# A change to a kernel

A Trainium2 kernel in raw Bass. Each change is traced through the code before it is run; then its result is given, and at the end why.

## The inputs

The reference program's inputs, by name, type and shape:

~~~text
L0_attn_hidden: float32 [8, 1024, 128]
L0_attn_w_norm_in: float32 [128]
L0_attn_w_in_proj: float32 [128, 1544]
L0_attn_conv_w: float32 [256, 1, 4]
L0_attn_conv_b: float32 [256]
L0_attn_w_dt: float32 [8, 256]
L0_attn_b_dt: float32 [256]
L0_attn_A_log: float32 [8]
L0_attn_D: float32 [8]
L0_attn_w_norm_out: float32 [256]
L0_attn_w_out_proj: float32 [256, 128]
L0_ffn_Wg: float32 [128, 8]
L0_ffn_W1: float32 [8, 128, 256]
L0_ffn_b1: float32 [8, 256]
L0_ffn_W2: float32 [8, 256, 128]
L0_ffn_b2: float32 [8, 128]
~~~

## The kernel

This version passes the check below. Parts that the changes do not touch are left out, as marked.

~~~python
from contextlib import ExitStack
import numpy as np
import concourse.bass as bass
from concourse import mybir
ALU = mybir.AluOpType
ACT = mybir.ActivationFunctionType
F32 = mybir.dt.float32
F32R = mybir.dt.float32r
BF16 = mybir.dt.bfloat16
I32 = mybir.dt.int32
AX = mybir.AxisListType.X
P = 128
BATCH, SEQ, D = 8, 1024, 128
TOK = BATCH * SEQ
TILES = TOK // P
TG = 4
# ... lines 17 to 23 left out
NB = DI // P
# ... lines 25 to 48 left out
class Signal:
    def __init__(self, nc, name, per):
        self.sem, self.per = nc.alloc_semaphore(name), per
    def of(self, idx, k=None):
        return idx * self.per + (self.per if k is None else k)
# ... lines 54 to 83 left out
def build(nc, hidden, w_norm_in, w_in, conv_w, conv_b, w_dt, b_dt, a_log, d_skip, w_norm_out, w_out,
# ... lines 85 to 88 left out
    banks = [nc.alloc_psum_tensor(f"bank{i}", [P, 512], F32) for i in range(8)]
# ... lines 90 to 121 left out
def attention(nc, buffers, xall, banks, hidden, w_norm_in, w_in, conv_w, conv_b, w_dt, b_dt, a_log,
# ... lines 123 to 129 left out
    PE, DVE, SE, PL = nc.tensor, nc.vector, nc.scalar, nc.gpsimd
    ident = keep("ident", [P, P])
# ... lines 132 to 141 left out
    wo = keep("wo", [P, NB, D])
# ... lines 143 to 271 left out
    xtok_ready = sig("xtok_ready")
# ... lines 273 to 275 left out
    xw_ready = sig("xw_ready", 2)
# ... lines 277 to 313 left out
    def fr_uses(f, g):
# ... lines 315 to 318 left out
        def made(key):
            return ((key,), emptied[key][0], f, emptied[key][1]) if f is not None else None
        seq = []
        for i in range(TG):
            seq += [made(key) for key in SOON[i]]
            if g is not None:
                seq.append((("xtr", i), xtok_ready, g * TG + i, 1))
            seq += [made(key) for key in LATE[i][0:2]]
            if g is not None:
# ... lines 328 to 345 left out
    class Front:
        def __init__(self, g, f, before, seq=None):
            self.seq, self.before = seq or fr_uses(f, g), before
            self.at = {u[0]: n for n, u in enumerate(self.seq) if u}
        def bank(self, *key):
            return banks[self.at[key] % 2]
        def free(self, eng, *key):
            both = self.before + self.seq
            n = len(self.before) + self.at[key] - 2
            while n >= 0 and both[n] is None:
# ... lines 356 to 391 left out
    def pool_identity(pl):
        for n, least in enumerate((LN_EPS * RMS_EPS, LN_EPS, RMS_EPS)):
            PL.memset(eps[:, n:n + 1], least).then_inc(const_step.sem, 1)
        PL.memset(ident[:], 0.0).then_inc(const_step.sem, 1)
        pl.wait_ge(const_step.sem, 4)
        PL.affine_select(out=ident[:], in_=ident[:], compare_op=ALU.not_equal, fill=1.0, base=0,
# ... lines 398 to 463 left out
    def dve_prepare_small(dve):
        dve.wait_ge(v_loaded, V_LOADS)
        for n in range(NB):
            DVE.tensor_scalar(wo[:, n, :], wo_raw[:, n, :], wn_out[:, n:n + 1], None, ALU.mult
# ... lines 468 to 474 left out
    def pe_prepare(pe):
        pe.wait_ge(const_step.sem, CONST_IDENT)
        pe.wait_ge(w_loaded, W_LOADS)
        PE.transpose(banks[7][0:NH, 0:P], wraw[:, O_DT:PROJ], ident[:]).then_inc(prep_pe.sem, 1)
        pe.wait_ge(prep.sem, 2)
        PE.matmul(banks[6][:, 0:DI], wdt_in_t, wdt_rows, start=True, stop=True).then_inc(prep_pe.sem, 1)
# ... lines 481 to 528 left out
    def pe_front(pe, f, par, fr, key):
        bank = fr.bank(key)
        fr.free(pe, key)
        if key == "h":
            pe.wait_ge(h_ready.sem, h_ready.of(f))
            for i in range(TG):
                mm = PE.transpose(bank[:, col(i)], h[:, i, :], ident[:])
        elif key == "a":
# ... lines 537 to 541 left out
            for k, term in enumerate((dtv, dta)):
                for n in range(NB):
                    for i in range(TG):
                        mm = PE.matmul(bank[i * HROWS:(i + 1) * HROWS, 0:P], hsum[:, n, :], term[:, n, col(i)],
                                       start=k + n == 0, stop=k + n == NB, skip_group_check=True)
        else:
# ... lines 548 to 553 left out
            PE.matmul(bank[:], whi[:, w], thi[:], start=True, stop=False)
            PE.matmul(bank[:], whi[:, w], tlo[:], start=False, stop=False)
            mm = PE.matmul(bank[:], wlo[:, w], thi[:], start=False, stop=True)
# ... lines 557 to 559 left out
    def act_front(act, f, par, fr, key):
        if key == "h":
# ... lines 562 to 564 left out
            SE.activation(thi[:], fr.bank("h")[:], ACT.Copy).then_inc(thi_ready.sem, 1)
        if key in ("dt0", "dt1"):
# ... lines 567 to 570 left out
            SE.activation(dta[:, n, :], fr.bank(key)[:], ACT.Abs, bias=bdt[:, n:n + 1]).then_inc(dta_ready.sem, 1)
        if key in ("x0", "x1"):
# ... lines 573 to 579 left out
            SE.activation(xraw[:, par, n, KC - 1:], fr.bank(key)[:], ACT.Copy).then_inc(xraw_ready.sem, 1)
        if key in ("b0", "b1", "b2", "b3"):
# ... lines 582 to 586 left out
            SE.activation(bt[par][:, j, :], fr.bank(key)[:], ACT.Copy).then_inc(bt_ready.sem, 1)
        if key in ("c0", "c2", "c3"):
# ... lines 589 to 591 left out
            SE.copy(ct[par][:, int(key[1]), :], fr.bank(key)[:]).then_inc(cta_ready.sem, 1)
        if key in ("z0", "z1"):
# ... lines 594 to 597 left out
            SE.activation(zt[par][:, n, :], fr.bank(key)[:], ACT.Copy).then_inc(z_ready.sem, 1)
# ... lines 599 to 643 left out
                DVE.tensor_scalar(xt[par][:, n, :], src, cw[:, n, 0:1], cb[:, n:n + 1], ALU.mult, ALU.add
                                  ).then_inc(conv_step.sem, 1)
            else:
                dve.wait_ge(conv_step.sem, conv_step.of(f, step - NB + 1))
                DVE.scalar_tensor_tensor(out=xt[par][:, n, :], in0=src, scalar=cw[:, n, k:k + 1],
                                         in1=xt[par][:, n, :], op0=ALU.mult, op1=ALU.add
                                         ).then_inc(conv_step.sem, 1)
    def dve_front(dve, f, par, fr, key, seq=0):
        if key == "h":
            dve.wait_ge(thi_ready.sem, thi_ready.of(f))
            if due(f - 1):
                dve.wait_ge(fr_done.sem, fr_done.of(f - 1, 16))
            DVE.tensor_tensor(tlo[:], fr.bank("h")[:], thi[:].bitcast(F32), ALU.subtract).then_inc(tlo_ready.sem, 1)
        if key in ("dt0", "dt1"):
            n = int(key[2])
            dve.wait_ge(dta_ready.sem, dta_ready.of(f, n + 1))
            if n == 0 and due(f - 1):
                dve.wait_ge(fr_done.sem, fdone(f - 1, "a"))
            DVE.tensor_scalar(dtv[:, n, :], fr.bank(key)[:], bdt[:, n:n + 1], 0.0, ALU.add, ALU.max
                              ).then_inc(dtv_ready.sem, 1)
        if key == "a":
            dve.wait_ge(fr_done.sem, fdone(f, "a"))
            if due(f - 1):
                dve.wait_ge(part_ready.sem, part_ready.of(f - 1))
            DVE.tensor_tensor_scan(cs[:], ones[:], fr.bank("a")[:, 0:P], 0.0, ALU.mult, ALU.add
                                   ).then_inc(scan_ready.sem, 1)
        if key == "parts":
            dve.wait_ge(scan_ready.sem, scan_ready.of(f))
            if due(f - 2):
                for i in range(TG):
                    dve.wait_ge(rows_ready[par][i], ROW_COPIES * seq)
            DVE.tensor_copy(csplit[:, par, 0, :], cs[:]).then_inc(part_ready.sem, 1)
            dve.wait_ge(part_ready.sem, part_ready.of(f, 1))
            DVE.tensor_tensor(csplit[:, par, 1, :], cs[:], csplit[:, par, 0, :].bitcast(F32), ALU.subtract
                              ).then_inc(part_ready.sem, 1)
        if key == "c1":
            dve.wait_ge(fr_done.sem, fdone(f, "c1"))
            if due(f - 2):
                dve.wait_ge(yy_done.sem, yy_done.of((f - 2) * TG + TG - 1))
            DVE.tensor_copy(ct[par][:, 1, :], fr.bank("c1")[:]).then_inc(ctd_ready.sem, 1)
        if key == "zheld":
            dve.wait_ge(zsig_step.sem, zsig_step.of(f, 1))
            DVE.tensor_scalar(zsig[par][:], zsig[par][:], EXP_MAX, None, ALU.min).then_inc(zheld.sem, 1)
        if key == "xt":
            dve.wait_ge(xsig_step.sem, xsig_step.of(f))
            DVE.tensor_tensor(xt[par][:], xraw[:, par, :, 0:GT], xt[par][:], ALU.mult).then_inc(xt_ready.sem, 1)
    def pool_history(pl, f, par, first_of_batch):
        if due(f - 2):
            pl.wait_ge(xt_ready.sem, xt_ready.of(f - 2))
        if first_of_batch:
            apart(pl, f)
            PL.memset(xraw[:, par, :, 0:KC - 1], 0.0).then_inc(hist_ready.sem, 1)
        else:
            if due(f - 1):
                pl.wait_ge(xraw_ready.sem, xraw_ready.of(f - 1))
            apart(pl, f)
            PL.tensor_copy(xraw[:, par, :, 0:KC - 1], xraw[:, 1 - par, :, GT:GT + KC - 1]
                           ).then_inc(hist_ready.sem, 1)
    def pe_decays(pe, t, i, g, par, seq):
        c = col(i)
        pe.wait_ge(rows_ready[par][i], ROW_COPIES * (seq + 1))
        apart(pe, t)
        for hf in range(2):
            if due(t - 1):
                pe.wait_ge(m_ready.sem, m_ready.of(t - 1, hf + 1))
            PE.matmul(banks[2 + hf][:], parts[:, par, c], rows[par][:, hf::2, c], start=True,
                      stop=False)
            PE.matmul(banks[2 + hf][:], ident16[:], later[:].rearrange("p (o l) -> p o l", o=1
                                                                       ).to_broadcast([P, HH, P]),
                      start=False, stop=True).then_inc(dd_done.sem, 1)
    def pe_scores(pe, t, i, g, par):
        if i == 0:
            pe.wait_ge(bt_ready.sem, bt_ready.of(g))
            pe.wait_ge(cta_ready.sem, cta_ready.of(g))
            pe.wait_ge(ctd_ready.sem, ctd_ready.of(g))
        if due(t - 1):
            pe.wait_ge(mg_ready.sem, mg_ready.of(t - 1))
        for j in range(NP):
            for q in range(2):
                half = slice(q * NS, (q + 1) * NS)
# ... lines 724 to 734 stand in the diff
        if due(t - 1):
            pe.wait_ge(state_ready.sem, state_ready.of(t - 1))
        for j in range(NP):
            mm = PE.transpose(banks[7][:, col(j)], bt[par][:, j, c], ident[:])
        mm.then_inc(btr_done.sem, 1)
        if due(t - 1):
            pe.wait_ge(y_step.sem, y_step.of(t - 1, 3))
        for n in range(NB):
            PE.matmul(banks[6][:, col(n)], sel_e[:, n, :], parts[:, par, c], start=True, stop=True,
                      skip_group_check=True)
        last = parts[:, par, i * P + P - 1:i * P + P]
        PE.matmul(banks[6][:, DI:DI + NH], last.to_broadcast([P, P]), sel_a[:], start=True, stop=True,
                  skip_group_check=True).then_inc(ee_done.sem, 1)
    def pe_out_tile(pe, t, tp, last=False):
        pe.wait_ge(y4_ready.sem, y4_ready.of(t))
        pe.wait_ge(ysum_ready.sem, ysum_ready.of(t))
        if last:
            pe.wait_ge(state_ready.sem, state_ready.of(t))
        else:
            pe.wait_ge(btok_ready.sem, btok_ready.of(t + 1))
        bank = banks[7]
        for n in range(NB):
            PE.matmul(bank[:, 0:D], y4[:, n, :], wo[:, n, :], start=n == 0, stop=n == NB - 1)
        PE.matmul(bank[:, D:2 * D], ysum[:], ones[:], start=True, stop=True).then_inc(oo_done.sem, 1)
    def pe_y(pe, t, i, g, par, tp, first_tile):
        pe.wait_ge(xtok_ready.sem, xtok_ready.of(t))
        pe.wait_ge(e_ready.sem, e_ready.of(t))
        pe.wait_ge(mg_ready.sem, mg_ready.of(t, 1))
        for slot in range(NH):
            if slot == HH:
                pe.wait_ge(mg_ready.sem, mg_ready.of(t, 2))
            hd = 2 * (slot % HH) + slot // HH
            q, n = hd % 4, hd // 4
            PE.matmul(banks[6][q * HD:(q + 1) * HD, col(n)], xtok[:, hd * HD:(hd + 1) * HD], mg[:, slot, :],
                      start=True, stop=True, skip_group_check=True)
        if due(t - 1):
            pe.wait_ge(state_ready.sem, state_ready.of(t - 1))
        for hd in range(NH):
            q, n = hd % 4, hd // 4
            mm = PE.matmul(banks[6][q * HD:(q + 1) * HD, DI + n * P:DI + (n + 1) * P],
                           state[:, 1 - tp, hd // 2, hd % 2, :], ct[par][:, hd // 2, col(i)],
                           start=True, stop=True, skip_group_check=True)
        mm.then_inc(yy_done.sem, 1)
        pe.wait_ge(btok_ready.sem, btok_ready.of(t))
        pe.wait_ge(xw_ready.sem, xw_ready.of(t))
        if due(t - 1):
            pe.wait_ge(og_ready.sem, og_ready.of(t - 1))
        for j in range(NP):
            mm = PE.matmul(banks[7][:, col(j, 2 * HD)], btok[:, col(j)], xw[:, col(j, 2 * HD)], start=True,
                           stop=True,
                           skip_group_check=True)
        mm.then_inc(ss_done.sem, 1)
    def act_decays(act, t, tp):
        for hf in range(2):
            act.wait_ge(dd_done.sem, dd_done.of(t, hf + 1))
            if hf == 0 and due(t - 1):
                act.wait_ge(mg_ready.sem, mg_ready.of(t - 1))
                act.wait_ge(xw_ready.sem, xw_ready.of(t - 1))
            SE.activation(m[:, hf * HH:(hf + 1) * HH, :], banks[2 + hf][:].rearrange("p (h l) -> p h l", l=P),
                          ACT.Exp).then_inc(m_ready.sem, 1)
    def act_turned(act, t, i, tp, fr):
        act.wait_ge(xtr_done.sem, xtr_done.of(t))
        if due(t - 1):
            act.wait_ge(yy_done.sem, yy_done.of(t - 1))
            act.wait_ge(xw_ready.sem, xw_ready.of(t - 1))
        SE.activation(xtok[:], fr.bank("xtr", i)[:, 0:DI], ACT.Copy).then_inc(xtok_ready.sem, 1)
        act.wait_ge(btr_done.sem, btr_done.of(t))
        if due(t - 1):
            act.wait_ge(ss_done.sem, ss_done.of(t - 1))
        SE.activation(btok[:], banks[7][:], ACT.Copy).then_inc(btok_ready.sem, 1)
        act.wait_ge(ee_done.sem, ee_done.of(t))
        if due(t - 1):
            act.wait_ge(y_step.sem, y_step.of(t - 1))
            act.wait_ge(dec_ready.sem, dec_ready.of(t - 1))
        SE.activation(edec[:], banks[6][:, 0:DI + NH], ACT.Exp).then_inc(e_ready.sem, 1)
    def act_square(act, t, tp):
        act.wait_ge(y4_ready.sem, y4_ready.of(t))
        if due(t - 1):
            act.wait_ge(ysum_ready.sem, ysum_ready.of(t - 1))
        SE.activation(ysq[:], y4[:], ACT.Square).then_inc(ysq_ready.sem, 1)
    def act_out(act, t, i, par, g):
        if i == 0:
            if due(g - 2):
# ... lines 818 to 996 left out
    def pe_wg(pe):
        pe.wait_ge(v_loaded, V_LOADS)
        pe.wait_ge(cleared.sem, 1)
        PE.matmul(banks[5][:, 0:NE], ones[:], wg[:], start=True, stop=True).then_inc(prep_wg.sem, 1)
# ... lines 1001 to 1004 left out
    def pe_route_turn(pe, q, fr):
        pe.wait_ge(x2_ready.sem, x2_ready.of(q))
        fr.free(pe, "turn", q)
        for i in range(TG):
            mm = PE.transpose(fr.bank("turn", q)[:, col(i)], xall[:, q * TG + i, 0:D], ident[:])
        mm.then_inc(x2_turned.sem, 1)
    def act_route_turn(act, q, fr):
# ... lines 1012 to 1014 left out
        SE.activation(x2t, fr.bank("turn", q)[:], ACT.Copy).then_inc(x2t_ready.sem, 1)
    def pe_route_logits(pe, q, fr):
        pe.wait_ge(x2t_ready.sem, x2t_ready.of(q))
        fr.free(pe, "logits", q)
        for i in range(TG):
            mm = PE.matmul(fr.bank("logits", q)[:, i * NE:(i + 1) * NE], x2t[:, col(i)], wgc[:], start=True,
                           stop=True, skip_group_check=True)
# ... lines 1022 to 1028 left out
    def pe_route_places(pe, q, fr):
        pe.wait_ge(route.sem, route.of(q, COUNTED))
        fr.free(pe, "places", q)
        out_ = fr.bank("places", q)[:, 0:NPAIR * TG]
        PE.matmul(out_, before16[:], count16[:, :, 1:TG + 1], start=True, stop=False)
        mm = PE.matmul(out_, ones16[:], total16[:, :, 0:TG], start=False, stop=True)
        if q + 1 in (SPLIT, GROUPS):
            mm = PE.matmul(fr.bank("places", q)[:, NPAIR * TG:NPAIR * TG + NPAIR], ones16[:], total16[:, :, TG],
                           start=True, stop=True, skip_group_check=True)
# ... lines 1038 to 1097 left out
                                 ).then_inc(route.sem, 1)
        dve.wait_ge(route.sem, route.of(q, 13))
        DVE.scalar_tensor_tensor(out=number, in0=product, scalar=0.5, in1=lower, op0=ALU.mult, op1=ALU.add
                                 ).then_inc(route.sem, 1)
        if due(q - 1):
            dve.wait_ge(pos_done.sem, pos_done.of(q - 1))
        DVE.tensor_copy(count16[:, :, 0:1], total16[:, :, TG:TG + 1]).then_inc(route.sem, 1)
        dve.wait_ge(route.sem, route.of(q, 14))
        DVE.tensor_tensor(marks, pair_number[:].rearrange("p (o e) -> p o e", o=1).to_broadcast([P, TG, NPAIR]),
                          number.rearrange("p (t o) -> p t o", o=1).to_broadcast([P, TG, NPAIR]), ALU.is_equal
                          ).then_inc(route.sem, 1)
        dve.wait_ge(route.sem, route.of(q, 16))
        DVE.tensor_tensor_scan(total16[:].rearrange("p e t -> p (e t)"), chain16[:].rearrange("p e t -> p (e t)"),
                               count16[:].rearrange("p e t -> p (e t)"), 0.0, ALU.mult, ALU.add
                               ).then_inc(route.sem, 1)
    def dve_route_index(dve, q):
        at = route_bank["places", q][:, 0:NPAIR * TG].rearrange("p (e t) -> p e t", e=NPAIR)
        dve.wait_ge(pos_done.sem, pos_done.of(q))
        if q + 1 in (SPLIT, GROUPS):
            n = half_of(q)
            DVE.tensor_copy(rows_of[:, n, :], route_bank["places", q][:, NPAIR * TG:NPAIR * TG + NPAIR]
                            ).then_inc(rows_counted.sem, 1)
            dve.wait_ge(rows_counted.sem, n + 1)
        DVE.tensor_tensor(spot[:], count16[:, :, 1:TG + 1], at, ALU.mult).then_inc(route.sem, 1)
        dve.wait_ge(route.sem, route.of(q, PLACED))
        DVE.tensor_reduce(place[:], spot[:].rearrange("p e t -> p t e"), AX, ALU.add).then_inc(route.sem, 1)
        dve.wait_ge(route.sem, route.of(q, PLACED + 1))
        DVE.scalar_tensor_tensor(out=row_index[:, group(q)], in0=pair[:, 3, :], scalar=float(BUCKET), in1=place[:],
                                 op0=ALU.mult, op1=ALU.add).then_inc(route.sem, 1)
    def pool_gap(pl, q):
        pl.wait_ge(route.sem, route.of(q))
        if due(q - 1):
            pl.wait_ge(gap_step.sem, gap_step.of(q - 1))
        PL.tensor_tensor(gap[:, 0, :], mtop[:, 0, group(q)], mtop[:, 1, group(q)], ALU.subtract
                         ).then_inc(gap_step.sem, 1)
        PL.tensor_tensor(gap[:, 1, :], rank_of[:, 0, group(q)], rank_of[:, 1, group(q)], ALU.subtract
                         ).then_inc(gap_step.sem, 1)
        pl.wait_ge(gap_step.sem, gap_step.of(q, 2))
        PL.tensor_scalar(gap[:, 2, :], gap[:, 1, :], 1.0, -1.0, ALU.min, ALU.max).then_inc(gap_step.sem, 1)
        pl.wait_ge(gap_step.sem, gap_step.of(q, 3))
        PL.tensor_tensor(gap[:, 3, :], gap[:, 0, :], gap[:, 2, :], ALU.mult).then_inc(gap_step.sem, 1)
        pl.wait_ge(gap_step.sem, gap_step.of(q, 4))
        pl.wait_ge(xscale.sem, xscale.of(q))
        PL.tensor_tensor(gap[:, 1, :], gap[:, 3, :], xall[:, group(q), C_SCALE], ALU.mult).then_inc(gap_step.sem, 1)
        pl.wait_ge(gap_step.sem, gap_step.of(q, 5))
        PL.tensor_scalar(xall[:, group(q), C_UPPER], gap[:, 1, :], 0.0, None, ALU.min).then_inc(gap_step.sem, 1)
        PL.tensor_scalar(xall[:, group(q), C_LOWER], gap[:, 1, :], -1.0, 0.0, ALU.mult, ALU.min
                         ).then_inc(gap_step.sem, 1)
    def pool_scatter(pl, q, i):
        t = q * TG + i
        pl.wait_ge(route.sem, route.of(q))
        pl.wait_ge(xcoef.sem, xcoef.of(q))
        pl.wait_ge(gap_step.sem, gap_step.of(q))
        PL.indirect_dma_start(rows_d, bass.IndirectOffsetOnAxis(row_index[:, t:t + 1], 0), xall[:, t, :], None
                              ).then_inc(scattered[half_of(q)], 16)
    def pool_scatter_group(pl, q):
        pool_gap(pl, q)
        for i in range(TG):
            pool_scatter(pl, q, i)
    SCATTERED = [(b - a) * TG * 16 for a, b in HALVES]
    def run(eng, what, b, u, last, moe=None):
        g = b * GB + u
        dyn = static if isinstance(b, int) else dynamic
        par = u
        ahead = not (last and u == GB - 1)
        f = g + 1 if ahead else None
        prior = fr_uses(g, g - 1 if not (isinstance(g, int) and g == 0) else None)
        if isinstance(g, int) and g == 0:
            prior = [x for x in prior if x]
        fr = Front(g, f, prior)
        norm = not (last)
        for i in range(TG):
            t, tp = g * TG + i, i % 2
            what(eng, t=t, i=i, g=g, f=f, par=par, tp=tp, fr=fr, dyn=dyn, norm=norm, moe=None if ahead else moe, seq=b,
                 end_of_batch=u == GB - 1 and i == TG - 1, begin=isinstance(t, int) and t == 0, fu=(u + 1) % GB)
    def pe_body(pe, t, i, g, f, par, tp, fr, dyn, norm, moe, seq, end_of_batch, begin, fu):
        if f is not None and i == 0:
            pe_front(pe, f, fu, fr, "h")
        pe_decays(pe, t, i, g, par, seq)
        if f is not None and i:
# ... lines 1178 to 1184 stand in the diff
        if not begin:
            pe_out_tile(pe, t - 1, 1 - tp)
        for q in plan("turn", g, i):
            pe_route_turn(pe, q, fr)
        for q in plan("logits", g, i):
            pe_route_logits(pe, q, fr)
        for q in plan("places", g, i):
            pe_route_places(pe, q, fr)
# ... lines 1193 to 1198 stand in the diff
        act_decays(act, t, tp)
        if i == 1 and due(g - 1):
            act_rms(act, g - 1, 1 - par, 1)
        if f is not None and i == 3:
            act_x_sigmoid(act, f, fu, 2)
        if f is not None and i:
            for key in SOON[i]:
                act_front(act, f, fu, fr, key)
        if not begin:
            act_square(act, t - 1, 1 - tp)
        act_turned(act, t, i, tp, fr)
        if i == 0:
            act_z_sigmoid(act, g, par, 2)
        if f is not None and i == 1:
            act_softplus(act, f, 0)
        if f is not None and i == 3:
            act_z_sigmoid(act, f, fu, 0)
        if f is not None:
            for key in LATE[i]:
                act_front(act, f, fu, fr, key)
        if f is not None and i == 2:
            act_x_sigmoid(act, f, fu, 0)
        if not begin:
            act_out(act, t - 1, (i - 1) % TG, par if i else 1 - par, g)
        for q in plan("turn", g, i):
            act_route_turn(act, q, fr)
        if i == 0 and due(g - 1):
            act_rms(act, g - 1, 1 - par, 0)
        for q in plan("scale", g, i):
            act_route_scale(act, q, 0)
        for q in plan("logits", g, i):
            act_route_logits(act, q)
        if f is not None and i == 1:
            act_softplus(act, f, 1)
        if i == 1 and norm:
            act_ln1_scale(act, g + 2)
        for q in plan("scale", g, i):
            act_route_scale(act, q, 1)
        if i == 1 and due(g - 1):
            act_post(act, g - 1, 1 - par)
        if i == 3 and due(g - 1):
            act_ln2(act, g - 1, 0)
        if f is not None and i == 2:
            act_x_sigmoid(act, f, fu, 1)
        if i == 3 and norm:
            act_h(act, g + 2, par, dyn)
        if f is not None and i == 3:
            act_z_sigmoid(act, f, fu, 1)
        if i == 3 and due(g - 1):
            act_ln2(act, g - 1, 1)
    def dve_body(dve, t, i, g, f, par, tp, fr, dyn, norm, moe, seq, end_of_batch, begin, fu):
        has_post = not (isinstance(g, int) and g == 0)
        fseq = seq if fu else seq + 1
        if f is not None and i == 0:
            dve_front(dve, f, fu, fr, "h")
        if f is not None and i == 1:
            dve_front(dve, f, fu, fr, "dt0")
            dve_front(dve, f, fu, fr, "dt1")
            dve_conv(dve, f, fu, range(0, 2))
        if f is not None and i == 2:
            dve_conv(dve, f, fu, range(5, 9))
        if f is not None and i == 3:
            dve_front(dve, f, fu, fr, "a")
            dve_front(dve, f, fu, fr, "c1")
        dve_scores(dve, t, tp)
        if i == 0 and norm:
            dve_stats(dve, g + 2, dyn)
        if i == 0 and has_post and not (isinstance(g, int) and g == 1):
            dve_post2(dve, g - 2, dyn)
        if f is not None and i == 1:
            dve_conv(dve, f, fu, range(2, 5))
        if i == 2 and has_post:
            dve_post1(dve, g - 1, 1 - par, dyn)
            dve_post1_stats(dve, g - 1)
        if f is not None and i == 3:
            dve_front(dve, f, fu, fr, "parts", fseq)
            dve_front(dve, f, fu, fr, "zheld")
            dve_front(dve, f, fu, fr, "xt")
        for q in plan("stats", g, i):
            dve_route_stats(dve, q)
# ... lines 1279 to 1288 left out
    def pool_body(pl, t, i, g, f, par, tp, fr, dyn, norm, moe, seq, end_of_batch, begin, fu):
        pool_tile(pl, t, i, g, par, tp, begin)
        if i == 0:
            if f is not None:
# ... lines 1293 to 1311 left out
    def tensor_program(pe, moe):
        pe_prepare(pe)
        fr = Front(None, 0, [])
# ... lines 1315 to 1324 left out
        pe_out_tile(pe, T_LAST, T_LAST % 2, last=True)
# ... lines 1326 to 1330 left out
        fr = Front(None, 0, [])
# ... lines 1332 to 1362 left out
        fr = Front(None, 0, [])
# ... lines 1364 to 1377 left out
        fr = tail_front()
# ... lines 1379 to 1391 left out
        fr = tail_front()
# ... lines 1393 to 1504 left out
    this.ident = ident
# ... lines 1506 to 1544 left out
def experts(nc, buffers, xall, banks, att, rows_d, pairs_d, w2_d, out):
# ... lines 1546 to 1549 left out
    PE, DVE, SE, PL = nc.tensor, nc.vector, nc.scalar, nc.gpsimd
# ... lines 1551 to 1577 left out
    ident = att.ident
# ... lines 1579 to 1636 left out
    def pe_skip(pe):
        pe.wait_ge(table.sem, table.of(1))
        pe.wait_ge(att.lg_held.sem, att.lg_held.of(att.g_last))
        PE.matmul(banks[1][:, 0:UNITS - EARLY], att.ones[:], again[:, 0:UNITS - EARLY], start=True, stop=True
# ... lines 1641 to 1650 left out
    def dve_table(dve, n, half):
# ... lines 1652 to 1723 left out
        if n == 1:
            DVE.tensor_tensor(seen, wanted, start, ALU.subtract).then_inc(table.sem, 1)
            after(28)
            DVE.tensor_scalar(again[:], ident[:], seen, float(P), ALU.mult, ALU.mult).then_inc(table.sem, 2)
# ... lines 1728 to 1756 left out
    def pe_turn(pe, s):
# ... lines 1758 to 1761 left out
        for u in in_step(s):
            pe.wait_ge(hn_ready.sem, hn_ready.of(u))
            mm = PE.transpose(turn_at(s)[:, col(u % 2)], hn[:, u % HN, :], ident[:])
# ... lines 1765 to 1792 left out
    BOUNDED = "the table is made from counts that the program bounds"
    def pe_choose(pe, u):
# ... lines 1795 to 1797 left out
        chosen[u] = nc.values_load_multi_w_load_instructions(table_i[n][row:row + 1, 2:4], engines=(mybir.EngineType.PE,),
                                                             min_val=0, max_val=NE - 1,
                                                             skip_runtime_bounds_check_because=BOUNDED)[1]
    def pe_up(pe, u):
# ... lines 1802 to 1807 left out
        for n in range(2 * FB):
            mm = PE.matmul(up_at(u)[:, col(n)], w1c[:, u % WR, col(n)], ht[:, (u // 2) % HT, col(u % 2)], start=True,
                           stop=True, skip_group_check=True)
# ... lines 1811 to 1829 left out
    def pe_down(pe, u):
# ... lines 1831 to 1837 left out
        for k, e in enumerate(chosen.pop(u)):
            o = down_at(u)[:, col(k)]
            PE.matmul(o, bias_of(u, k, FB).to_broadcast([P, P]), ident[:], start=True, stop=False, is_transpose=True,
                      skip_group_check=True)
            for n in range(FB):
                mm = PE.matmul(o, hid[:, u % HID, k, n, :], w2[:, bass.ds(e, 1), n, :].rearrange("p o d -> p (o d)"),
                               start=False, stop=n == FB - 1, skip_group_check=True)
# ... lines 1845 to 2049 left out
~~~

## The check

Each version is built for the chip and then run in the instruction-level simulator with its race detector on. The run must end, and the outputs must be finite and agree with the reference within bounds. A version can fail by a data race, a semaphore race, a deadlock, NaN or inf, wrong values, a read of memory that it has not written, or a refusal by the build. The simulator fills memory that was never written with NaN and refuses most reads of bytes that still belong to an earlier tile.

## Change 1, to the kernel above

~~~diff
--- before.py
+++ after.py
@@ -724,11 +724,16 @@
                 mm = PE.matmul(banks[4 + q][:, col(j)], bt[par][half, j, col(i)], ct[par][half, j, col(i)],
                                start=True, stop=True, skip_group_check=True)
         mm.then_inc(gg_done.sem, 1)
-    def pe_turns(pe, t, i, g, par, fr):
+    def pe_between(pe, fr, i):
+        PE.matmul(fr.bank("xtr", i)[:, 2 * P:4 * P], ident[:], wo[:].rearrange("p n d -> p (n d)"), start=True,
+                  stop=True, skip_group_check=True)
+    def pe_turns(pe, t, i, g, par, fr, last=False):
         c = col(i)
         if i == 0:
             pe.wait_ge(xt_ready.sem, xt_ready.of(g))
         fr.free(pe, "xtr", i)
+        if last:
+            pe_between(pe, fr, i)
         for n in range(NB):
             mm = PE.transpose(fr.bank("xtr", i)[:, col(n)], xt[par][:, n, c], ident[:])
         mm.then_inc(xtr_done.sem, 1)
@@ -1178,7 +1183,7 @@
             for key in SOON[i]:
                 pe_front(pe, f, fu, fr, key)
         pe_scores(pe, t, i, g, par)
-        pe_turns(pe, t, i, g, par, fr)
+        pe_turns(pe, t, i, g, par, fr, f is None)
         if f is not None:
             for key in LATE[i][0:2]:
                 pe_front(pe, f, fu, fr, key)
@@ -1193,6 +1198,9 @@
         if f is not None and i == 2:
             pe_front(pe, f, fu, fr, "a")
         pe_y(pe, t, i, g, par, tp, begin)
+        if f is None and i == TG - 1:
+            for n in range(2):
+                pe_between(pe, fr, i)
     def act_body(act, t, i, g, f, par, tp, fr, dyn, norm, moe, seq, end_of_batch, begin, fu):
         if f is not None and i == 0:
             act_front(act, f, fu, fr, "h")
~~~

### Trace

1. The diff, hunk by hunk.
 - A new `pe_between(pe, fr, i)` issues one matmul with stationary `ident[:]` and moving `wo` flattened, into `fr.bank("xtr", i)[:, 2 * P:4 * P]`, columns 256..511 of bank 0 or 1.
 - `pe_turns` gains `last` and calls `pe_between` after `fr.free` and before the transposes.
 - `pe_body` passes `f is None`.
 - After `pe_y`, with `f is None` and i = 3, two more `pe_between` calls are made. No semaphore is touched.

2. When do they run? `ahead = not (last and u == GB - 1)`, so `f` is None only in the final group. TOK = 8192 gives 64 tiles and 16 groups, so g = 15 and t = 60..63. Additions: one matmul at each of i = 0, 1, 2, 3, and two more at t = 63.

3. Shapes. Front keys `z0`, `z1` and loops over `range(NB)` filling `0:DI` in 128-column pieces fit NB = 2. `wo` is `[P, NB, D]`, so 256 moving columns meet 256 output columns. Contraction is 128 partitions. The output is 1 KiB per partition inside one 2 KiB bank, written by TensorE in F32, which is legal. `ident` and `wo` both come from `keep` with only a shape, so no printed line gives them different types.

4. Are `wo` and `ident` written first? `dve_prepare_small` writes `wo`. `pe_out_tile(t - 1)` has read `wo` on this queue since tile 1, behind `y4_ready` waits. At t = 60 many such waits have passed. `ident` served every earlier transpose, and `pe_prepare` waits for `CONST_IDENT`. Both reads close here.

5. Does the first insertion overwrite a bank still being emptied? `fr.free(pe, "xtr", i)` precedes it and walks back from two uses earlier, skipping None entries. That is the bank's previous occupant. The matmul inherits this protection even though its columns differ from those of the transposes.

6. Does `start=True` harm the transposes? The Trainium skill's PSUM page says `first_mm` clears bits over the whole bank in the written quadrants, not data. The new group starts and stops in one instruction. Transposes to columns 0..255 follow in issue order, and the tensor engine page says matmuls complete in program order. ACT reads `[:, 0:DI]` only after `xtr_done`, incremented on the last transpose, so the new write is finished too.

7. The pair after `pe_y` at t = 63: can ACT still be reading the bank? The reader is `SE.activation(xtok[:], fr.bank("xtr", i)[:, 0:DI], ...)` with `xtok_ready` on completion. `pe_y` opens with `pe.wait_ge(xtok_ready.sem, xtok_ready.of(t))`, target 64 if `sig` defaults to one per use. PE passes it only after that read, so this reader is ordered.

8. Can another use occupy the same bank between `xtr` 3 and the pair? Call the `xtr` 3 slot n. `for key in LATE[i][0:2]` in `fr_uses` adds two slots, n+1 and n+2, if `LATE[3]` holds two keys; they are None here because `f` is None. A route use planned at i = 3 would follow. If it comes directly next at n+3, it has the other parity and the other bank. A second use would land at n+4, in this bank.

9. What would such a second use suffer? `turn` fills all 512 columns and would be overwritten; `logits` or `places` would share the bank with a DVE or ACT reader. The waits in `pe_y` name `xtok`, `e`, `mg`, `state`, `btok`, `xw` and `og`, none of them an emptying of a route bank. The table behind `plan` and lines 328 to 345 are left out, so a second use at i = 3 cannot be established.

10. Are earlier occupants safe? Anything at n-2 or before in the bank was awaited by `fr.free` for `xtr` 3. With `f` None, `pe_front` contributes no occupant. The `pe_body` lines show no experts' work on PE in this group.

11. What follows the pair? `pe_out_tile(T_LAST)` writes bank 7, and later uses of bank 0 or 1 on PE come in queue order. Their readers wait for increments on later instructions. The spare columns 256..511 of `xtr` are read by nobody. The bits left set matter only to a matmul without a start, and the later `logits` and `places` groups open with `start=True`.

12. Deadlock: no wait or increment was added, so every count stands. Weighing: numerics, shapes and the first insertion close. The riskiest access is the pair after `pe_y`, closed for its known reader by the `xtok_ready` wait. The residual risk is a route use of equal parity at g = 15, i = 3, which would be a bank race. The forecast is a pass.

Verdict before the run: it passes the check (chance of passing: 77 in 100).

### Result

The version passed the check. It also gave the right result on a Trainium2 chip.

## Why change 1 passed

A near version failed with a data race:

~~~text
PsumBankConflict: PSUM bank conflict (core 0): Activation READ(bank1) and the earlier PE WRITE(bank1) both use PSUM bank 1, partitions 0-31, and nothing orders them: the earlier instruction is PE instruction #3776 and engine Activation is only synchronized with PE instructions through #3775.
Prior Instruction I-7327 :  PE Matmult out=[dt.float32@bank1_set+256:[[512, 128], [1, 256]]] in=[dt.float32@wo_set:[[256, 128], [1, 256]], dt.float32@ident_set:[[128, 128], [1, 128]]] start_tensor_calc=True stop_tensor_calc=True tile_size=(128, 128) tile_position=(0, 0) 
[cut]
~~~

From that version to this one:

~~~diff
--- before.py
+++ after.py
@@ -725,6 +725,6 @@
                                start=True, stop=True, skip_group_check=True)
         mm.then_inc(gg_done.sem, 1)
-    def pe_between(pe, fr):
-        PE.matmul(fr.bank("xtr", TG - 1)[:, 2 * P:4 * P], ident[:], wo[:].rearrange("p n d -> p (n d)"), start=True,
+    def pe_between(pe, fr, i):
+        PE.matmul(fr.bank("xtr", i)[:, 2 * P:4 * P], ident[:], wo[:].rearrange("p n d -> p (n d)"), start=True,
                   stop=True, skip_group_check=True)
     def pe_turns(pe, t, i, g, par, fr, last=False):
@@ -733,10 +733,9 @@
             pe.wait_ge(xt_ready.sem, xt_ready.of(g))
         fr.free(pe, "xtr", i)
+        if last:
+            pe_between(pe, fr, i)
         for n in range(NB):
             mm = PE.transpose(fr.bank("xtr", i)[:, col(n)], xt[par][:, n, c], ident[:])
         mm.then_inc(xtr_done.sem, 1)
-        if last:
-            PE.matmul(fr.bank("xtr", i)[:, 2 * P:4 * P], ident[:], wo[:].rearrange("p n d -> p (n d)"), start=True,
-                      stop=True, skip_group_check=True)
         if due(t - 1):
             pe.wait_ge(state_ready.sem, state_ready.of(t - 1))
@@ -1202,5 +1201,5 @@
         if f is None and i == TG - 1:
             for n in range(2):
-                pe_between(pe, fr)
+                pe_between(pe, fr, i)
     def act_body(act, t, i, g, f, par, tp, fr, dyn, norm, moe, seq, end_of_batch, begin, fu):
         if f is not None and i == 0:
~~~

The most fragile place is bank 0 or 1 inside `pe_turns`, where ACT empties what PE has just turned. ACT waits for `xtr_done` and then reads `fr.bank("xtr", i)[:, 0:DI]`. Here the added matmul stands after `fr.free(pe, "xtr", i)` and before the transposes. The increment on the last transpose therefore covers it, since the Trainium skill's tensor engine page says matmuls complete in program order.

The near version issued the same matmul after `mm.then_inc(xtr_done.sem, 1)`. Its message has a PE write of `wo` against `ident` at `bank1_set+256`, instruction #3776, with Activation synchronized only through #3775. Likely #3775 is the incrementing transpose and the reader is the `xtok` copy; the printed part does not name the reader. The columns differ, yet the bank and partitions 0-31 are shared. The rule is stated by the message and by the skill's PSUM page: two engines on one bank and quadrant must be ordered, whatever the columns.

The pair after `pe_y` has the same place and bank in both versions, because `i == TG - 1` there. `pe.wait_ge(xtok_ready.sem, xtok_ready.of(t))` at the head of `pe_y` puts it after ACT's read. The bits cleared by `start=True` hurt nothing, as no accumulation group is open across it.

The trace in hindsight. The forecast was right. Step 6 decided it: the new write precedes the increment on the last transpose, which ACT awaits. Step 7 rightly closed the pair at t = 63 with target 64. Step 5 rested partly on the left-out rest of `free`. Step 8 assumed two keys in `LATE[3]`, and steps 8 and 9 left the route plan open; step 11 took the later readers as waiting on later increments, partly unseen. The simulator's pass shows no such bank conflict in its run, and the correct chip result agrees without proving the order.

To carry over. When a matmul without its own increment is added to a PSUM bank that another engine empties, check that it is issued before the increment that reader awaits, or after a wait on the reader's completion; disjoint columns of the bank do not help.
